# A change to a kernel

A Trainium2 kernel in raw Bass. Each change is traced through the code before it is run; then its result is given, and at the end why.

## The inputs

The reference program's inputs, by name, type and shape:

~~~text
x: float32 [6250, 128]
src: int32 [100000]
dst: int32 [100000]
edge_type_100: int32 [100000]
edge_type_8: int32 [100000]
L0_gnn_relation_embeds: float32 [100, 128]
L0_gnn_mlp_w1: float32 [128, 512]
L0_gnn_mlp_b1: float32 [512]
L0_gnn_mlp_w2: float32 [512, 128]
L0_gnn_mlp_b2: float32 [128]
L0_gnn_c_r: float32 [1, 128]
L0_gnn_W: float32 [128, 128]
L0_gnn_W_r: float32 [128, 128]
L0_gnn_a: float32 [384]
L1_gnn_weight: float32 [8, 128, 128]
L1_gnn_bias: float32 [128]
~~~

## The kernel

This version passes the check below. Parts that the changes do not touch are left out, as marked.

~~~python
from contextlib import ExitStack
import concourse.bass as bass
from concourse import mybir
ALU = mybir.AluOpType
ACT = mybir.ActivationFunctionType
ENG = mybir.EngineType
F32 = mybir.dt.float32
BF16 = mybir.dt.bfloat16
I32 = mybir.dt.int32
ds = bass.ds
P = 128
N, D = 6250, 128
NW = -(-N // P)
LASTN = N - (NW - 1) * P
E = 100000
EP, EC = 125, 800
R = 100
HID = 512
HK = HID // P
R8 = 8
F_DST, F_POS, F_SRC, F_TYPE, F_MSG, NF = 0, 1, 2, 3, 4, 5
C_A3, C_ONE, C_SRC, C_TYPE, ROW = 128, 129, 130, 131, 132
ACC = 130
T_S, TC, TS = 129, 229, 230
# ... lines 25 to 38 stand in the diff
KS = -(-BLOCKS_S // P)
TAIL = P * QB
TWO_PI_A = 6.28125
# ... lines 42 to 48 stand in the diff
        def sb(name, shape, dt=F32):
            return ctx.enter_context(nc.sbuf_tensor(name, shape, dt))
        def sem(name):
            return ctx.enter_context(nc.semaphore(name))
        def dram(name, shape, dt=F32):
            return nc.dram_tensor(name, shape, dt, kind="Internal").ap()
        bank = [ctx.enter_context(nc.psum_tensor(f"bank{i}", [P, 512], F32)) for i in range(8)]
# ... lines 56 to 60 left out
        iota_c = sb("iota_c", [P, P])
        iota_p = sb("iota_p", [P, 1])
        iota_cb = sb("iota_cb", [P, P], BF16)
        ident = sb("ident", [P, P])
# ... lines 65 to 75 stand in the diff
        rec = area[0:EP, 0:EC * NF].rearrange("p (c f) -> p c f", f=NF)
        edge_i = {k: column(n, I32) for n, k in enumerate(("src", "dst", "t100", "t8"))}
        hi_i = column(4, I32)
        hi = {"src": column(5, BF16)[:, 0:EC], "dst": column(5, BF16)[:, EC:2 * EC]}
        mask = column(6, BF16)[:, 0:EC]
        rank = column(7)
# ... lines 82 to 93 stand in the diff
        padded = sb("padded", [P, NW])
        junkw = sb("junkw", [P, NW])
# ... lines 96 to 106 left out
        xs = sb("xs", [P, NW, D])
        stats = sb("stats", [P, NW, 6])
# ... lines 109 to 111 left out
        ln_r = sb("ln_r", [P, NW])
        ln_b = sb("ln_b", [P, NW])
# ... lines 114 to 121 stand in the diff
        wsb = sb("wsb", [P, 2, P])
        emb_sb = sb("emb_sb", [R, D])
# ... lines 124 to 127 left out
        b1_sb = sb("b1_sb", [P, HK])
        b2_sb = sb("b2_sb", [P, 1])
# ... lines 130 to 140 stand in the diff
        rel_a = sb("rel_a", [P, 2, GA])
# ... lines 142 to 148 stand in the diff
        whole = early[:, (HK + 1) * R:(HK + 2) * R]
        oneT_a = sb("oneT_a", [P, 2, CB, P], BF16)
        ring = NW * ACC
        rows_a = area[:, ring:ring + HB * GA * ROW].rearrange("p (h j f) -> p h j f", h=HB, j=GA)
        rows_b = area[:, ring:ring + HB * CB * ROW].rearrange("p (h b q f) -> p h b q f", h=HB, b=GB, q=QB)
        onew_b = area[:, ring + HB * CB * ROW:ring + HB * CB * ROW + 2 * CB * P].rearrange(
            "p (h s e) -> p h s e", h=2, s=CB)
        msg_c = area[:, ring:ring + HC * GC * D].rearrange("p (g j d) -> p g j d", g=HC, j=GC)
        rel_b = sb("rel_b", [P, 2, GB, QB])
        junk_b = sb("junk_b", [P, CB, R], BF16)
        sel_b = sb("sel_b", [P, 2, CB])
# ... lines 160 to 165 stand in the diff
        msg_o = area[:, NW * ACC:NW * ACC + HR * R8 * D].rearrange("p (t c) -> p t c", t=HR)
        edges_in = sem("edges_in")
        weights_in = sem("weights_in")
# ... lines 169 to 171 left out
        vstep = sem("vstep")
        pstep = sem("pstep")
        counted = sem("counted")
# ... lines 175 to 177 left out
        table_out = sem("table_out")
        tables = sem("tables")
# ... lines 180 to 185 stand in the diff
        slot_out = sem("slot_out")
        tails_made = sem("tails_made")
# ... lines 188 to 191 left out
        hid_copied = sem("hid_copied")
        theta_done = sem("theta_done")
# ... lines 194 to 201 stand in the diff
        h_ready = sem("h_ready")
        h_turned = sem("h_turned")
# ... lines 204 to 211 left out
        a_one = [sem(f"a_one{h}") for h in range(2)]
        a_turned = [sem(f"a_turned{h}") for h in range(2)]
        a_oneT = [sem(f"a_oneT{h}") for h in range(2)]
# ... lines 215 to 218 left out
        b_one = [sem(f"b_one{h}") for h in range(2)]
        b_turned = [sem(f"b_turned{h}") for h in range(2)]
# ... lines 221 to 235 stand in the diff
        c_msg = [sem(f"c_msg{g}") for g in range(HC)]
        c_sum = [sem(f"c_sum{g}") for g in range(HC)]
        c_added = [sem(f"c_added{g}") for g in range(HC)]
        x_done = sem("x_done")
        out_done = sem("out_done")
        def entries(engine, side, which, first, count, top):
            _, values = nc.values_load_multi_w_load_instructions(
# ... lines 243 to 247 left out
        def since(eng, s, value):
            if not isinstance(value, int) or value > 0:
                eng.wait_ge(s, value)
        def turns(eng, count):
            def run(body):
                body(0)
                with eng.Fori(1, count) as i:
                    body(i)
            return run
        class Chain:
            def __init__(self, eng, s):
                self.eng, self.s, self.n, self.k = eng, s, 0, 0
            def link(self, ins):
# ... lines 261 to 266 stand in the diff
                    self.first, self.each, self.start = self.n, each, start
                    self.n = self.first + (i - start) * each
            def end(self, count):
                assert self.k == self.each, (self.k, self.each)
                self.n, self.k = self.first + (count - self.start) * self.each, 0
# ... lines 272 to 275 left out
        def _(sp):
# ... lines 277 to 280 left out
            sp.dma_start(wsb[:, 0, :], W).then_inc(weights_in, 16)
            sp.dma_start(wsb[:, 1, :], W_r).then_inc(weights_in, 16)
            sp.dma_start(emb_sb[:, :], emb).then_inc(weights_in, 16)
            sp.dma_start(w1_sb[:, :], w1).then_inc(weights_in, 16)
            sp.dma_start(w2_sb[:, :, :], w2.rearrange("(k p) n -> p k n", p=P)).then_inc(weights_in, 16)
            sp.dma_start(w8_sb[:, :, :], w8.rearrange("r p n -> p r n")).then_inc(weights_in, 16)
            with nc.allow_non_contiguous_dma(reason="short vectors turned onto the partitions"):
                sp.dma_start(b1_sb[:, :], b1.rearrange("(k p) -> p k", p=P)).then_inc(weights_in, 16)
# ... lines 289 to 304 stand in the diff
                sp.dma_start(tabi_d[s].rearrange("t (p k) -> p t k", p=P), wo_i[:, :, 0:k]).then_inc(table_out, 16)
                sp.wait_ge(table_out, 32 * (n + 1))
                sp.dma_start(tab_i[s][:, :], tabi_d[s]).then_inc(tables, 16)
                sp.dma_start(tab_w[s][:, :], tabw_d[s].rearrange("(o c) -> o c", o=1).to_broadcast([P, P * k])).then_inc(tables, 16)
            sp.wait_ge(tables, 64)
            sp.wait_ge(tails_out, 32)
            sp.wait_ge(recs_out, 1)
            @turns(sp, TURNS_A)
            def _(i):
                for k in range(HB):
                    since(sp, a_idx[k], i)
                    o = entries(ENG.SP, "d", 0, (i * HB + k) * GA, GA, E)
                    for j in range(GA):
                        sp.dma_start(rec_a[:, k, j, :], rec_d[ds(o[j], P), :]).then_inc(a_rec[k], 16)
            for k in range(HB):
                sp.wait_ge(a_sent[k], 16 * GA * TURNS_A)
            def load_rows(i, k):
                since(sp, b_sum[k], i)
                o = entries(ENG.SP, "s", 0, (i * HB + k) * GB, GB, E)
                for b in range(GB):
                    sp.dma_start(rows_b[:, k, b, :, :], rows_d[ds(o[b], P * QB), :].rearrange(
                        "(p q) f -> p q f", q=QB)).then_inc(b_rows[k], 16)
            @turns(sp, TURNS_B)
            def _(i):
                for k in range(HB):
                    load_rows(i, k)
            load_rows(TURNS_B, 0)
            msg_v = msg_d.rearrange("(w p r) d -> p w (r d)", p=P, r=R8)
# ... lines 333 to 340 stand in the diff
                for g in range(HC):
                    since(sp, c_msg[g], 16 * GC * i)
                    since(sp, c_one[g], i)
                    o = entries(ENG.SP, "d", 0, i * (GC * HC) + g * GC, GC, E)
                    for j in range(GC):
                        sp.dma_start(rec_c[:, g, j, :], rec_d[ds(o[j], P), :]).then_inc(c_rec[g], 16)
            sp.wait_ge(x_done, 1)
            sp.dma_start(out[0:(NW - 1) * P, :].rearrange("(w p) d -> p w d", p=P), xs[:, 0:NW - 1, :]).then_inc(out_done, 16)
# ... lines 349 to 351 left out
        def _(pool):
            steps = Chain(pool, pstep)
# ... lines 354 to 368 left out
                    nc.gpsimd.tensor_tensor(pos["src"][:, :], pos["src"][:, :], part[t % 2][:, :], ALU.add).then_inc(part_added, 1)
# ... lines 370 to 374 left out
            with pool.If(unsorted):
                pool.wait_ge(posd_made, 1)
                with pool.Fori(0, EC) as c:
                    nc.gpsimd.tensor_copy(idx_slot[:, :], pos_i[:, ds(c, 1)])
                    nc.gpsimd.tensor_copy(rec_slot[:, :], rec[:, ds(c, 1), :].rearrange("p c f -> p (c f)")).then_inc(pstep, 1)
                    pool.wait_ge(pstep, steps.k + 1 + c)
                    pool.sem_inc(held, 1)
# ... lines 382 to 385 left out
                    pool.sem_inc(held, 1)
            with pool.Else():
# ... lines 388 to 395 stand in the diff
                    pool.wait_ge(a_idx[k], i + 1)
                    pool.wait_ge(a_rows[k], i + 1)
                    pool.sem_inc(held, 1)
                    for j in range(GA):
                        nc.gpsimd.indirect_dma_start(
                            out=rows_d[0:E, :], out_offset=bass.IndirectOffsetOnAxis(ap=idx_a[:, k, j:j + 1], axis=0),
                            in_=rows_a[:, k, j, :], in_offset=None, bounds_check=E - 1,
                            oob_is_err=False).then_inc(a_sent[k], 16)
            @turns(pool, TURNS_B)
            def _(i):
                for k in range(HB):
                    p, n = k % 2, 2 * i + k // 2
# ... lines 408 to 416 stand in the diff
                for g in range(HC):
                    pool.wait_ge(c_rec[g], 16 * GC * (i + 1))
                    since(pool, c_sum[g], i)
                    pool.sem_inc(held, 1)
                    for j in range(GC):
                        nc.gpsimd.indirect_dma_start(
                            out=msg_c[:, g, j, :], out_offset=None, in_=msg_d[:, :],
                            in_offset=bass.IndirectOffsetOnAxis(ap=rec_c[:, g, j, F_MSG:F_MSG + 1].bitcast(I32), axis=0),
                            bounds_check=NW * P * R8 - 1, oob_is_err=False).then_inc(c_msg[g], 16)
        @block.vector
        def _(dve):
            v = nc.vector
            steps = Chain(dve, vstep)
# ... lines 430 to 454 stand in the diff
            link(v.tensor_reduce(falls[:, 0:1], mask[:, 0:EC - 1], mybir.AxisListType.X, ALU.add))
            link(v.tensor_scalar(nexthi[0:EP - 1, :], nexthi[0:EP - 1, :], 7, None, ALU.arith_shift_right))
# ... lines 457 to 469 stand in the diff
                link(v.tensor_tensor_scan(upto[k][:, :], tot[k][:, :], tot[k][:, :], 0.0, ALU.add, ALU.bypass))
                link(v.tensor_tensor(junkw[:, :], upto[k][:, :], tot[k][:, :], ALU.subtract))
                link(v.tensor_tensor(base[k][:, :], bank[n][0:EP, 64:64 + NW], junkw[0:EP, :], ALU.add))
            v.tensor_scalar(unsorted_i[:, :], bank[0][0:1, 128:129], 1.0, None, ALU.min).then_inc(flag_i, 1)
            for n, (s, k, size, kk, off) in enumerate((("d", "dst", P, KD, 0), ("s", "src", P * QB, KS, KD))):
# ... lines 475 to 481 left out
                for c in range(kk):
                    number = chunk_no[:, off + c:off + c + 1]
                    link(v.tensor_scalar(junkw[:, :], cumblk[:, :], number, 0.0, ALU.is_le, ALU.add,
                                         accum_out=wcol[:, c:c + 1]))
# ... lines 486 to 507 left out
            def norm(n):
# ... lines 509 to 514 left out
                v.tensor_scalar(ln_v[:, :], ln_v[:, :], 1e-5, None, ALU.add).then_inc(var_ready, 1)
                dve.wait_ge(std_ready, n)
# ... lines 517 to 538 stand in the diff
                                    ALU.subtract).then_inc(rest_mid, 1)
                def lower(t):
                    dve.wait_ge(mid, i * HR + t + 1)
                    v.tensor_tensor(part_of_table(i * HR + t, 2), rest[:, t, 0:TC], part_of_table(i * HR + t, 1),
                                    ALU.subtract).then_inc(low, 1)
# ... lines 544 to 554 stand in the diff
            dve.wait_ge(part_added, NW)
            v.tensor_copy(rec[:, :, F_POS], pos["src"][:, :])
            v.tensor_copy(rec[:, :, F_SRC], edge_i["src"][:, :])
            v.tensor_copy(rec[:, :, F_TYPE], edge_i["t100"][:, :])
            v.scalar_tensor_tensor(rec[:, :, F_MSG].bitcast(I32), edge_i["src"][:, :], float(R8), edge_i["t8"][:, :],
                                   ALU.mult, ALU.add).then_inc(recs_made, 1)
            dve.wait_ge(flag_i, 1)
# ... lines 562 to 567 stand in the diff
                            lambda: v.tensor_tensor_scan(rank[:, :], mask[:, :], mask[:, :], base["dst"][:, ds(b, 1)],
                                                         ALU.add, ALU.max),
                            lambda: v.tensor_tensor(part[0][:, :], mask[:, :], rank[:, :], ALU.mult),
                            lambda: v.tensor_tensor(pos["dst"][:, :], pos["dst"][:, :], part[0][:, :], ALU.add))):
                        make().then_inc(posd_step, 1)
                        dve.wait_ge(posd_step, 4 * b + t + 1)
                v.tensor_copy(pos_i[:, :], pos["dst"][:, :]).then_inc(posd_made, 1)
            dve.wait_ge(tables, 64)
            @turns(dve, TURNS_A)
            def _(i):
                steps.turn(i, 3 * HB)
                for k in range(HB):
                    p, n = k % 2, 2 * i + k // 2
                    dve.wait_ge(a_rec[k], 16 * GA * (i + 1))
                    link(v.tensor_tensor(rel_a[:, p, :], rec_a[:, k, :, F_DST],
                                         tab_w["d"][:, ds((i * HB + k) * GA, GA)], ALU.subtract))
                    since(dve, a_turned[p], n)
                    for j in range(GA):
                        last = v.tensor_scalar(one_a[:, p, j, :], iota_cb[:, :], rel_a[:, p, j:j + 1], None, ALU.is_equal)
                    last.then_inc(a_one[p], 1)
                    link(v.scalar_tensor_tensor(q_a[:, p, :], rel_a[:, p, :], -127.0, rel_a[:, p, :], ALU.add, ALU.mult))
                    link(v.tensor_scalar(m_a[:, p, :], q_a[:, p, :], 0.0, OUT, ALU.is_gt, ALU.mult))
                    since(dve, a_sent[k], 16 * GA * i)
                    v.tensor_copy(rows_a[:, k, :, C_SRC:ROW], rec_a[:, k, :, F_SRC:F_TYPE + 1])
                    v.tensor_tensor(idx_a[:, k, :], m_a[:, p, :], rec_a[:, k, :, F_POS], ALU.add).then_inc(a_idx[k], 1)
            steps.end(TURNS_A)
            def one_hot(i, k):
                p, n = k % 2, 2 * i + k // 2
                dve.wait_ge(b_rows[k], 16 * GB * (i + 1))
# ... lines 597 to 610 stand in the diff
                                                  ALU.is_equal, ALU.mult, accum_out=sel_b[:, p, s:s + 1])
# ... lines 612 to 619 stand in the diff
                since(dve, b_added[(k - 1) % 2], 2 * i + (k + 1) // 2)
                for b in range(GB):
                    here = acc[:, ds(w[b], 1), :].rearrange("p o c -> p (o c)")
                    ins = v.tensor_tensor(here, here, bank[6 + k % 2][:, b * ACC:(b + 1) * ACC], ALU.add)
                    if b < GB - 1:
                        link(ins)
                ins.then_inc(b_added[k % 2], 1)
# ... lines 627 to 633 stand in the diff
                    if k:
                        add_sums(i, k - 1)
                    elif not isinstance(i, int):
                        add_sums(i - 1, HB - 1)
# ... lines 638 to 640 left out
            link(v.tensor_scalar(ln_d[:, :], acc[:, :, C_ONE], 0.0, 1e-12, ALU.is_equal, ALU.mult))
            link(v.tensor_tensor(ln_d[:, :], ln_d[:, :], acc[:, :, C_ONE], ALU.add))
# ... lines 643 to 659 stand in the diff
            def _(i):
                for t in range(HR + 1):
                    if t < HR:
                        dve.wait_ge(h_turned, NW + i * HR + t + 1)
                        v.tensor_copy(hT[:, t, :], bank[t % 2][:, 0:P]).then_inc(hT_ready, 1)
# ... lines 665 to 672 stand in the diff
                for g in range(HC):
                    dve.wait_ge(c_rec[g], 16 * GC * (i + 1))
# ... lines 675 to 677 left out
                    for j in range(GC):
                        last = v.tensor_scalar(one_c[:, g, j, :], iota_c[:, :], rel_c[:, g, j:j + 1], None, ALU.is_equal)
                    last.then_inc(c_one[g], 1)
                for g in range(HC):
# ... lines 682 to 686 left out
                    v.sem_inc(c_added[g], 1)
            steps.end(TURNS_C)
            v.sem_inc(x_done, 1)
# ... lines 690 to 695 stand in the diff
            for k in range(HK):
                s.activation(hidT[:, k, :], bank[5][:, k * R:(k + 1) * R], ACT.Relu, bias=b1_sb[:, k:k + 1])
            s.copy(wa[:, :], bank[6][:, 0:3]).then_inc(hid_copied, 1)
            act.wait_ge(angle, 1)
            s.activation(whole[:, :], th[:, :], ACT.Sin).then_inc(cosine, 1)
            def norm_turn(n, t, i):
                since(act, h_turned, (n - 1) * NW + i * HR)
                w = i * HR + t
                s.activation(h_t[:, t, :], xs[:, ds(w, 1), :].rearrange("p o d -> p (o d)"), ACT.Relu,
                             bias=ln_b[:, ds(w, 1)], scale=ln_r[:, ds(w, 1)]).then_inc(h_ready, 1)
# ... lines 706 to 709 left out
            def _(i):
                for t in range(HR):
                    norm_turn(1, t, i)
                for t in range(HR + 2):
                    if t < HR:
                        act.wait_ge(h_turned, i * HR + t + 1)
                        s.copy(hT[:, t, :], bank[t % 2][:, 0:P]).then_inc(hT_ready, 1)
                    if 1 <= t <= HR:
                        act.wait_ge(dense, i * HR + t)
                        s.copy(part_of_table(i * HR + t - 1, 0), bank[2 + (t - 1) % 4][:, 0:TC]).then_inc(high, 1)
                    if t >= 2:
                        act.wait_ge(rest_mid, i * HR + t - 1)
                        s.copy(part_of_table(i * HR + t - 2, 1), rest[:, t - 2, 0:TC]).then_inc(mid, 1)
# ... lines 723 to 729 left out
            def _(i):
                for pair in range(0, HB, 2):
                    for k in (pair, pair + 1):
                        copy_turned(a_turned, a_got, a_oneT, k % 2, 2 * i + k // 2, GA)
                    for k in (pair, pair + 1):
                        p, n = k % 2, 2 * i + k // 2
# ... lines 736 to 743 stand in the diff
            def _(i):
# ... lines 745 to 757 stand in the diff
            @turns(act, NW // HR)
            def _(i):
# ... lines 760 to 768 stand in the diff
            def mm(o, l, r, start=True, stop=True):
                return t_.matmul(o, l, r, start=start, stop=stop)
            pe.wait_ge(consts, 2)
            pe.wait_ge(weights_in, 16 * 11)
            t_.transpose(bank[4][:, 0:P], wsb[:, 0, :], ident[:, :])
            t_.transpose(bank[4][:, P:2 * P], wsb[:, 1, :], ident[:, :])
            t_.transpose(bank[4][:, 2 * P:2 * P + R], emb_sb[:, :], ident[0:R, 0:R]).then_inc(weightsT, 1)
# ... lines 776 to 799 left out
            def _(i):
                for t in range(HR + 1):
                    if t < HR:
                        turn_features(1, i, t)
                    if t >= 1:
                        pe.wait_ge(hT_ready, i * HR + t)
                        since(pe, rest_mid, i * HR + max(t - 4, 0))
                        to = bank[2 + (t - 1) % 4][:, 0:TC]
                        mm(to, hT[:, t - 1, :], rhs1[:, 0:TC], True, False)
# ... lines 809 to 825 stand in the diff
                        pe.wait_ge(a_oneT[p], n + 1)
# ... lines 827 to 833 stand in the diff
                        last.then_inc(a_got[p], 1)
            def src_scores(i, k):
                p, n = k % 2, 2 * i + k // 2
                w = entries(ENG.PE, "s", 1, (i * HB + k) * GB, GB, NW - 1)
                pe.wait_ge(b_oneT[p], n + 1)
                since(pe, b_lr[p], n)
                for j in range(CB):
                    to = bank[2 + 2 * p + j // 4][:, (j % 4) * R:(j % 4 + 1) * R]
                    for c in range(3):
                        last = mm(to, oneT_a[:, p, j, :],
                                  table[:, ds(w[j // QB], 1), c, T_S:TC].rearrange("p o c -> p (o c)"), c == 0, c == 2)
# ... lines 845 to 858 stand in the diff
                    src_scores(i, k)
                    if k:
# ... lines 861 to 871 stand in the diff
                    if t < HR:
# ... lines 873 to 886 stand in the diff
                    pe.wait_ge(c_one[g], i + 1)
                    pe.wait_ge(c_msg[g], 16 * GC * (i + 1))
                    since(pe, c_added[g], i)
                    for j in range(GC):
                        last = mm(bank[g][:, j * D:(j + 1) * D], one_c[:, g, j, :], msg_c[:, g, j, :])
                    last.then_inc(c_sum[g], 1)
# ... lines 893 to 910 left out
~~~

## The check

Each version is built for the chip and then run in the instruction-level simulator with its race detector on. The run must end, and the outputs must be finite and agree with the reference within bounds. A version can fail by a data race, a semaphore race, a deadlock, NaN or inf, wrong values, a read of memory that it has not written, or a refusal by the build. The simulator fills memory that was never written with NaN and refuses most reads of bytes that still belong to an earlier tile.

## Change 1, to the kernel above

~~~diff
--- before.py
+++ after.py
@@ -25,14 +25,14 @@
 FAR = 1.0e6
 OUT = 1048576.0
 HB = 4
-GA = 6
+GA = 4
 TURNS_A = -(-(-(-E // P) + NW) // (HB * GA))
 CHUNKS_D = TURNS_A * HB * GA
 QB, GB = 4, 2
 CB = QB * GB
 TURNS_B = -(-(-(-E // (P * QB)) + NW) // (HB * GB))
 BLOCKS_S = TURNS_B * HB * GB + GB
-GC, HC = 4, 3
+GC, HC = 4, 4
 TURNS_C = CHUNKS_D // (GC * HC)
 assert TURNS_C * GC * HC == CHUNKS_D
 KD = -(-CHUNKS_D // P)
@@ -42,7 +42,7 @@
 TWO_PI_B = 0.0019350051879882812
 TWO_PI_C = 6.283185307179586 - TWO_PI_A - TWO_PI_B
 PI = 3.1415925
-EXP_TOP = -88.7225
+TOP = 3.4028234e38
 ROUND = 12582912.0
 def build(nc, x, src, dst, t100, t8, emb, w1, b1, w2, b2, c_r, W, W_r, a, w8, bias, out):
     with ExitStack() as ctx:
@@ -65,11 +65,10 @@
         identb = sb("identb", [P, P], BF16)
         before = sb("before", [P, P])
         ones = sb("ones", [P, P])
-        ones3 = sb("ones3", [3, P], BF16)
         far = sb("far", [P, QB * ROW])
         farrec = sb("farrec", [P, QB * NF])
         chunk_no = sb("chunk_no", [P, KD + KS])
-        area = sb("area", [P, EC * (NF + 13)])
+        area = sb("area", [P, EC * (NF + 13) + 16])
         def column(n, dt=F32):
             view = area[0:EP, EC * (NF + n):EC * (NF + n + 1)]
             return view if dt == F32 else view.bitcast(dt)
@@ -82,12 +81,15 @@
         part = [column(8), column(9)]
         pos = {"src": column(10), "dst": column(11)}
         pos_i = column(12, I32)
+        unread = [column(n, BF16)[:, f:f + EC] for n in (7, 8, 9, 12) for f in (0, EC)]
         nexthi = sb("nexthi", [EP, 1], I32)
         nexthif = sb("nexthif", [EP, 1])
         cnt = {k: sb(f"cnt_{k}", [EP, NW]) for k in ("src", "dst")}
         tot = {k: sb(f"tot_{k}", [P, NW]) for k in ("src", "dst")}
         upto = {k: sb(f"upto_{k}", [P, NW]) for k in ("src", "dst")}
         base = {k: sb(f"base_{k}", [EP, NW]) for k in ("src", "dst")}
+        signs = sb("signs", [EP, NW + 1])
+        halves = sb("halves", [EP, NW])
         nblk = sb("nblk", [P, NW])
         nblk_i = sb("nblk_i", [P, NW], I32)
         cumblk = sb("cumblk", [P, NW])
@@ -114,8 +116,9 @@
         HR = 7
         h_t = sb("h_t", [P, HR, D])
         hT = sb("hT", [P, HR, P])
-        rest = area[:, 0:HR * TS].rearrange("p (t c) -> p t c", t=HR)
+        rest = area[:, EC * (NF + 11):EC * (NF + 11) + HR * TS].rearrange("p (t c) -> p t c", t=HR)
         table = sb("table", [P, NW, 3, TS], BF16)
+        signs_out = table[0:EP, :, :, :].rearrange("p w k c -> p (w k c)")[:, 0:HR * EC].rearrange("p (t c) -> p t c", t=HR)
         acc = area[:, 0:NW * ACC].rearrange("p (w c) -> p w c", c=ACC)
         rinv = sb("rinv", [P, NW])
         ez = area[:, NW * ACC:NW * ACC + HR * D].rearrange("p (t c) -> p t c", t=HR)
@@ -130,11 +133,10 @@
         cr_sb = sb("cr_sb", [P, 1])
         a_sb = sb("a_sb", [P, 3])
         w8_sb = sb("w8_sb", [P, R8, P])
-        bias_sb = sb("bias_sb", [1, P])
-        bias3 = sb("bias3", [1, 3, P], BF16)
-        biasr = sb("biasr", [1, 2, P])
-        biasm = sb("biasm", [3, R8, P], BF16)
+        bias_sb = sb("bias_sb", [P, P])
         wa = sb("wa", [P, 3])
+        xn = area[:, NW * ACC + HR * D:NW * ACC + 2 * HR * D].rearrange("p (t c) -> p t c", t=HR)
+        xn_stats = sb("xn_stats", [P, HR, 6])
         rhs1 = sb("rhs1", [P, TS])
         crow = sb("crow", [1, TS])
         rec_a = sb("rec_a", [P, HB, GA, NF])
@@ -142,7 +144,7 @@
         q_a = sb("q_a", [P, 2, GA])
         m_a = sb("m_a", [P, 2, GA])
         idx_a = sb("idx_a", [P, HB, GA], I32)
-        one_a = sb("one_a", [P, 2, CB, P], BF16)
+        one_a = sb("one_a", [P, HB, CB, P], BF16)
         early = one_a[:, :, :, :].rearrange("p h s e -> p (h s e)").bitcast(F32)
         hidT = early[:, 0:HK * R].rearrange("p (k r) -> p k r", k=HK)
         th = early[:, HK * R:(HK + 1) * R]
@@ -160,6 +162,7 @@
         sc_b = sb("sc_b", [P, 2, CB])
         lr_b = sb("lr_b", [P, 2, CB])
         wg_b = sb("wg_b", [P, 2, CB])
+        cap_b = sb("cap_b", [P, 2, CB])
         rec_c = sb("rec_c", [P, HC, GC, NF])
         rel_c = sb("rel_c", [P, HC, GC])
         one_c = onehots[:, :].rearrange("p (g j e) -> p g j e", g=HC, j=GC)
@@ -180,6 +183,10 @@
         recs_made = sem("recs_made")
         posd_made = sem("posd_made")
         posd_step = sem("posd_step")
+        posd_cleared = sem("posd_cleared")
+        signs_made = sem("signs_made")
+        halves_made = sem("halves_made")
+        hi_made = sem("hi_made")
         part_made = sem("part_made")
         part_added = sem("part_added")
         recs_out = sem("recs_out")
@@ -194,8 +201,6 @@
         angle = sem("angle")
         cosine = sem("cosine")
         rhs_ready = sem("rhs_ready")
-        bias_split = sem("bias_split")
-        bias_in = sem("bias_in")
         var_ready = sem("var_ready")
         std_ready = sem("std_ready")
         ln_ready = sem("ln_ready")
@@ -221,15 +226,20 @@
         b_oneT = [sem(f"b_oneT{h}") for h in range(2)]
         b_got = [sem(f"b_got{h}") for h in range(2)]
         b_lr = [sem(f"b_lr{h}") for h in range(2)]
+        b_cap = [sem(f"b_cap{h}") for h in range(2)]
         b_wg = [sem(f"b_wg{h}") for h in range(2)]
         held = sem("held")
-        b_onew = [sem(f"b_onew{h}") for h in range(2)]
+        b_onew = [sem(f"b_onew{h}") for h in range(HB)]
         b_sum = [sem(f"b_sum{h}") for h in range(HB)]
         b_added = [sem(f"b_added{h}") for h in range(2)]
         z_ready = sem("z_ready")
         z_exp = sem("z_exp")
+        z_down = sem("z_down")
+        x_new = sem("x_new")
+        x_kept = sem("x_kept")
         msg_done = sem("msg_done")
-        msg_half = [sem("msg_half0"), sem("msg_half1")]
+        msg_sum = sem("msg_sum")
+        msg_ready = sem("msg_ready")
         msg_out = sem("msg_out")
         c_rec = [sem(f"c_rec{g}") for g in range(HC)]
         c_one = [sem(f"c_one{g}") for g in range(HC)]
@@ -261,6 +271,12 @@
                 ins.then_inc(self.s, 1)
                 self.k += 1
                 self.eng.wait_ge(self.s, self.n + self.k)
+            def put(self, ins):
+                ins.then_inc(self.s, 1)
+                self.k += 1
+                return self.n + self.k
+            def after(self, value):
+                self.eng.wait_ge(self.s, value)
             def turn(self, i, each, start=1):
                 self.n, self.k = self.n + self.k, 0
                 if not isinstance(i, int):
@@ -289,16 +305,13 @@
                 sp.dma_start(b2_sb[:, :], b2.rearrange("(p o) -> p o", o=1)).then_inc(weights_in, 16)
                 sp.dma_start(cr_sb[:, :], c_r.rearrange("o p -> p o")).then_inc(weights_in, 16)
                 sp.dma_start(a_sb[:, :], a.rearrange("(k p) -> p k", p=P)).then_inc(weights_in, 16)
-            sp.dma_start(bias_sb[:, :], bias.rearrange("(o n) -> o n", o=1)).then_inc(weights_in, 16)
+            sp.dma_start(bias_sb[:, :], bias.rearrange("(o n) -> o n", o=1).to_broadcast([P, P])).then_inc(weights_in, 16)
             sp.dma_start(xs[:, 0:NW - 1, :], x[0:(NW - 1) * P, :].rearrange("(w p) d -> p w d", p=P)).then_inc(x_in, 16)
             sp.wait_ge(consts, 1)
             sp.dma_start(xs[0:LASTN, NW - 1, :], x[(NW - 1) * P:N, :]).then_inc(x_in, 16)
             sp.wait_ge(tails_made, 1)
             sp.dma_start(rows_d[E:E + TAIL, :].rearrange("(p q) f -> p (q f)", p=P), far[:, :]).then_inc(tails_out, 16)
             sp.dma_start(rec_d[E:E + TAIL, :].rearrange("(p q) f -> p (q f)", p=P), farrec[:, :]).then_inc(tails_out, 16)
-            sp.wait_ge(bias_split, 1)
-            for k in range(3):
-                sp.dma_start(biasm[k:k + 1, :, :], bias3[0:1, k:k + 1, :].to_broadcast([1, R8, P])).then_inc(bias_in, 16)
             for n, (s, k) in enumerate((("d", KD), ("s", KS))):
                 sp.wait_ge(table_made, n + 1)
                 sp.dma_start(tabw_d[s].rearrange("(p k) -> p k", p=P), w128[:, 0:k]).then_inc(table_out, 16)
@@ -333,8 +346,7 @@
             @turns(sp, NW // HR)
             def _(i):
                 for t in range(HR):
-                    sp.wait_ge(msg_half[0], i * HR + t + 1)
-                    sp.wait_ge(msg_half[1], i * HR + t + 1)
+                    sp.wait_ge(msg_ready, i * HR + t + 1)
                     sp.dma_start(msg_v[:, ds(i * HR + t, 1), :], msg_o[:, t:t + 1, :]).then_inc(msg_out, 16)
             @turns(sp, TURNS_C)
             def _(i):
@@ -388,8 +400,8 @@
                 pool.dma_start(rec_d[0:E, :].rearrange("(p c) f -> p (c f)", p=EP),
                                rec[:, :, :].rearrange("p c f -> p (c f)")).then_inc(slot_out, 16)
                 pool.wait_ge(slot_out, 16)
-            nc.gpsimd.memset(rows_a[:, :, :, C_ONE], 1.0)
-            nc.gpsimd.memset(acc[:, :, :], 0.0).then_inc(recs_out, 1)
+            nc.gpsimd.memset(rows_a[:, :, :, C_ONE], 1.0).then_inc(recs_out, 1)
+            nc.gpsimd.memset(acc[:, :, :], 0.0)
             @turns(pool, TURNS_A)
             def _(i):
                 for k in range(HB):
@@ -408,9 +420,12 @@
                     slot, used = before2(k, i)
                     since(pool, b_sum[slot], used)
                     pool.wait_ge(b_wg[p], n + 1)
-                    nc.gpsimd.tensor_tensor(onew_b[:, p, :, :], one_a[:, p, :, :],
-                                            wg_b[:, p, :].unsqueeze(2).to_broadcast([P, CB, P]),
-                                            ALU.mult).then_inc(b_onew[p], 1)
+                    pool.sem_inc(held, 1)
+                    nc.gpsimd.tensor_scalar(cap_b[:, p, :], wg_b[:, p, :], TOP, None, ALU.min).then_inc(b_cap[p], 1)
+                    pool.wait_ge(b_cap[p], n + 1)
+                    nc.gpsimd.tensor_tensor(onew_b[:, p, :, :], one_a[:, k, :, :],
+                                            cap_b[:, p, :].unsqueeze(2).to_broadcast([P, CB, P]),
+                                            ALU.mult).then_inc(b_onew[k], 1)
             pool.wait_ge(msg_out, 16 * NW)
             @turns(pool, TURNS_C)
             def _(i):
@@ -430,25 +445,20 @@
             link = steps.link
             v.memset(xs[:, NW - 1, :], 0.0).then_inc(consts, 1)
             v.memset(ones[:, :], 1.0)
-            v.memset(ones3[:, :], 1.0)
             v.memset(crow[:, :], 0.0)
             v.memset(rhs1[:, TC:TS], 0.0)
-            v.memset(pos["dst"][:, :], -1.0)
+            v.memset(signs[:, NW:NW + 1], -float(EC))
             link(v.memset(falls[:, :], 0.0))
             dve.wait_ge(iotas, 4)
+            v.tensor_scalar(halves[:, :], iota_c[0:EP, 0:NW], -1.0, 0.5, ALU.mult, ALU.add).then_inc(halves_made, 1)
             v.tensor_scalar(before[:, :], iota_c[:, :], iota_p[:, 0:1], None, ALU.is_gt)
             v.tensor_scalar(ident[:, :], iota_c[:, :], iota_p[:, 0:1], None, ALU.is_equal)
             v.tensor_scalar(identb[:, :], iota_c[:, :], iota_p[:, 0:1], None, ALU.is_equal)
             v.tensor_copy(iota_cb[:, :], iota_c[:, :]).then_inc(consts, 1)
-            dve.wait_ge(weights_in, 16 * 11)
-            link(v.tensor_copy(bias3[:, 0, :], bias_sb[:, :]))
-            link(v.tensor_tensor(biasr[:, 0, :], bias_sb[:, :], bias3[:, 0, :], ALU.subtract))
-            link(v.tensor_copy(bias3[:, 1, :], biasr[:, 0, :]))
-            link(v.tensor_tensor(biasr[:, 1, :], biasr[:, 0, :], bias3[:, 1, :], ALU.subtract))
-            v.tensor_copy(bias3[:, 2, :], biasr[:, 1, :]).then_inc(bias_split, 1)
             dve.wait_ge(edges_in, 16 * 5)
             link(v.tensor_scalar(hi_i[:, :], edge_i["dst"][:, :], 7, None, ALU.arith_shift_right))
-            link(v.tensor_copy(hi["dst"][:, :], hi_i[:, :]))
+            v.tensor_copy(hi["dst"][:, :], hi_i[:, :]).then_inc(hi_made, 1)
+            dve.wait_ge(hi_made, 1)
             link(v.tensor_scalar(hi_i[:, :], edge_i["src"][:, :], 7, None, ALU.arith_shift_right))
             link(v.tensor_copy(hi["src"][:, :], hi_i[:, :]))
             link(v.tensor_tensor(mask[:, 0:EC - 1], hi["dst"][:, 0:EC - 1], hi["dst"][:, 1:EC], ALU.is_gt))
@@ -457,13 +467,16 @@
             link(v.tensor_copy(nexthif[0:EP - 1, :], nexthi[0:EP - 1, :]))
             link(v.tensor_tensor(falls[0:EP - 1, 1:2], hi["dst"][0:EP - 1, EC - 1:EC], nexthif[0:EP - 1, :], ALU.is_gt))
             link(v.tensor_tensor(fall[:, :], falls[:, 0:1], falls[:, 1:2], ALU.add))
-            for k in ("dst", "src"):
-                with dve.Fori(0, NW) as b:
-                    steps.turn(b, 1, 0)
-                    link(v.tensor_scalar(mask[:, :], hi[k][:, :], iota_c[0:EP, ds(b, 1)], 0.0, ALU.is_equal, ALU.add,
-                                         accum_out=cnt[k][:, ds(b, 1)]))
-                steps.end(NW)
-            v.sem_inc(counted, 1)
+            with dve.Fori(0, NW // HR) as i:
+                steps.turn(i, 1, 0)
+                for t in range(HR):
+                    last = v.tensor_scalar(unread[t], hi["src"][:, :], iota_c[0:EP, ds(i * HR + t, 1)], 0.0,
+                                           ALU.is_equal, ALU.add, accum_out=cnt["src"][:, ds(i * HR + t, 1)])
+                link(last)
+            steps.end(NW // HR)
+            dve.wait_ge(signs_made, NW // HR)
+            link(v.tensor_tensor(cnt["dst"][:, :], signs[:, 0:NW], signs[:, 1:NW + 1], ALU.subtract))
+            v.tensor_scalar(cnt["dst"][:, :], cnt["dst"][:, :], 0.5, None, ALU.mult).then_inc(counted, 1)
             dve.wait_ge(totals, 1)
             for n, k in enumerate(("dst", "src")):
                 link(v.tensor_copy(tot[k][:, :], bank[n][:, 0:NW]))
@@ -517,22 +530,27 @@
                 link(v.reciprocal(ln_r[:, :], ln_d[:, :]))
                 v.scalar_tensor_tensor(ln_b[:, :], ln_m[:, :], -0.5, ln_r[:, :], ALU.mult, ALU.mult).then_inc(ln_ready, 1)
             dve.wait_ge(x_in, 32)
-            with dve.Fori(0, NW) as w:
-                steps.turn(w, 1, 0)
-                link(v.bn_stats(stats[:, ds(w, 1), :].rearrange("p o s -> p (o s)"),
-                                xs[:, ds(w, 1), :].rearrange("p o d -> p (o d)")))
-            steps.end(NW)
+            with dve.Fori(0, NW // HR) as i:
+                steps.turn(i, 1, 0)
+                for t in range(HR):
+                    last = v.bn_stats(stats[:, ds(i * HR + t, 1), :].rearrange("p o s -> p (o s)"),
+                                      xs[:, ds(i * HR + t, 1), :].rearrange("p o d -> p (o d)"))
+                link(last)
+            steps.end(NW // HR)
             norm(1)
             @turns(dve, NW // HR)
             def _(i):
-                def place(t):
-                    b = i * HR + t
-                    link(v.tensor_scalar(mask[:, :], hi["src"][:, :], iota_c[0:EP, ds(b, 1)], None, ALU.is_equal))
-                    link(v.tensor_tensor_scan(rank[:, :], mask[:, :], mask[:, :], base["src"][:, ds(b, 1)],
-                                              ALU.add, ALU.max))
+                def mark(t):
+                    return steps.put(v.tensor_scalar(mask[:, :], hi["src"][:, :], iota_c[0:EP, ds(i * HR + t, 1)], None,
+                                                     ALU.is_equal))
+                def scan(t, marked):
+                    steps.after(marked)
+                    return steps.put(v.tensor_tensor_scan(rank[:, :], mask[:, :], mask[:, :],
+                                                          base["src"][:, ds(i * HR + t, 1)], ALU.add, ALU.max))
+                def pick(t, scanned):
                     since(dve, part_added, i * HR + max(t - 1, 0))
+                    steps.after(scanned)
                     v.tensor_tensor(part[t % 2][:, :], mask[:, :], rank[:, :], ALU.mult).then_inc(part_made, 1)
-                    dve.wait_ge(part_made, b + 1)
                 def middle(t):
                     dve.wait_ge(high, i * HR + t + 1)
                     v.tensor_tensor(rest[:, t, 0:TC], bank[2 + t % 4][:, 0:TC], part_of_table(i * HR + t, 0),
@@ -544,11 +562,16 @@
                 steps.turn(i, 2 * HR)
                 for t in range(HR + 2):
                     if t < HR:
-                        place(t)
+                        since(dve, part_made, i * HR + t)
+                        marked = mark(t)
                     if 1 <= t <= HR:
                         middle(t - 1)
+                    if t < HR:
+                        scanned = scan(t, marked)
                     if t >= 2:
                         lower(t - 2)
+                    if t < HR:
+                        pick(t, scanned)
             steps.end(NW // HR)
             dve.wait_ge(low, NW)
             v.tensor_copy(rec[:, :, F_DST], edge_i["dst"][:, :])
@@ -562,6 +585,8 @@
             unsorted = nc.values_load(unsorted_i[0:1, 0:1], engines=[ENG.DVE], min_val=0, max_val=1,
                                       skip_runtime_bounds_check_because="the flag is clamped to 0..1")
             with dve.If(unsorted):
+                v.memset(pos["dst"][:, :], -1.0).then_inc(posd_cleared, 1)
+                dve.wait_ge(posd_cleared, 1)
                 with dve.Fori(0, NW) as b:
                     for t, make in enumerate((
                             lambda: v.tensor_scalar(mask[:, :], hi["dst"][:, :], iota_c[0:EP, ds(b, 1)], None, ALU.is_equal),
@@ -597,14 +622,15 @@
                 link(v.tensor_tensor(rel_b[:, p, :, :], rows_b[:, k, :, :, C_SRC],
                                      tab_w["s"][:, ds((i * HB + k) * GB, GB)].unsqueeze(2).to_broadcast([P, GB, QB]),
                                      ALU.subtract))
-                since(dve, b_onew[p], n)
+                since(dve, b_onew[k], i)
                 for s in range(CB):
-                    last = v.tensor_scalar(one_a[:, p, s, :], iota_cb[:, :], rel_b[:, p, s // QB, s % QB:s % QB + 1],
+                    last = v.tensor_scalar(one_a[:, k, s, :], iota_cb[:, :], rel_b[:, p, s // QB, s % QB:s % QB + 1],
                                            None, ALU.is_equal)
                 last.then_inc(b_one[p], 1)
             def score(i, k):
                 p, n = k % 2, 2 * i + k // 2
                 dve.wait_ge(b_got[p], n + 1)
+                since(dve, b_wg[p], n)
                 for s in range(CB):
                     last = v.scalar_tensor_tensor(junk_b[:, s, :], iota_c[:, 0:R], rows_b[:, k, s // QB, s % QB, C_TYPE:ROW],
                                                   bank[2 + 2 * p + s // 4][:, (s % 4) * R:(s % 4 + 1) * R],
@@ -612,8 +638,7 @@
                 link(last)
                 link(v.tensor_tensor(sc_b[:, p, :], sel_b[:, p, :],
                                      rows_b[:, k, :, :, C_A3].rearrange("p b q -> p (b q)"), ALU.add))
-                link(v.scalar_tensor_tensor(lr_b[:, p, :], sc_b[:, p, :], 0.2, sc_b[:, p, :], ALU.mult, ALU.max))
-                v.tensor_scalar(lr_b[:, p, :], lr_b[:, p, :], EXP_TOP, None, ALU.max).then_inc(b_lr[p], 1)
+                v.scalar_tensor_tensor(lr_b[:, p, :], sc_b[:, p, :], 0.2, sc_b[:, p, :], ALU.mult, ALU.max).then_inc(b_lr[p], 1)
             def add_sums(i, k):
                 w = entries(ENG.DVE, "s", 1, (i * HB + k) * GB, GB, NW - 1)
                 dve.wait_ge(b_sum[k], i + 1)
@@ -627,7 +652,7 @@
             one_hot(0, 0)
             @turns(dve, TURNS_B)
             def _(i):
-                steps.turn(i, HB * (3 + GB))
+                steps.turn(i, HB * (2 + GB))
                 for k in range(HB):
                     one_hot(i + (k + 1) // HB, (k + 1) % HB)
                     score(i, k)
@@ -643,17 +668,20 @@
             link(v.reciprocal(rinv[:, :], ln_d[:, :]))
             @turns(dve, NW // HR)
             def _(i):
-                steps.turn(i, 3 + HR)
-                z = acc[:, ds(i * HR, HR), 0:D]
-                xw = xs[:, ds(i * HR, HR), :]
-                link(v.tensor_tensor(z, z, rinv[:, ds(i * HR, HR)].unsqueeze(2).to_broadcast([P, HR, D]), ALU.mult))
-                v.tensor_scalar(ez[:, :, :], z, 0.0, None, ALU.min).then_inc(z_ready, 1)
-                link(v.scalar_tensor_tensor(xw, z, 0.0, xw, ALU.max, ALU.add))
+                steps.turn(i, 5)
+                w = ds(i * HR, HR)
+                z, xw = acc[:, w, 0:D], xs[:, w, :]
+                link(v.tensor_tensor(z, z, rinv[:, w].unsqueeze(2).to_broadcast([P, HR, D]), ALU.mult))
+                v.sem_inc(z_ready, 1)
+                since(dve, x_kept, i)
+                link(v.scalar_tensor_tensor(xn[:, :, :], z, 0.0, xw, ALU.max, ALU.add))
                 dve.wait_ge(z_exp, i + 1)
-                link(v.scalar_tensor_tensor(xw, ez[:, :, :], -1.0, xw, ALU.add, ALU.add))
+                link(v.scalar_tensor_tensor(xn[:, :, :], ez[:, :, :], -1.0, xn[:, :, :], ALU.add, ALU.add))
+                v.sem_inc(x_new, 1)
                 for t in range(HR):
-                    link(v.bn_stats(stats[:, ds(i * HR + t, 1), :].rearrange("p o s -> p (o s)"),
-                                    xs[:, ds(i * HR + t, 1), :].rearrange("p o d -> p (o d)")))
+                    last = v.bn_stats(xn_stats[:, t, :], xn[:, t, :])
+                link(last)
+                link(v.tensor_copy(stats[:, w, :], xn_stats[:, :, :]))
             steps.end(NW // HR)
             norm(2)
             @turns(dve, NW // HR)
@@ -665,8 +693,12 @@
                     if t >= 1:
                         dve.wait_ge(msg_done, i * HR + t)
                         since(dve, msg_out, 16 * HR * i)
-                        v.tensor_scalar(msg_o[:, t - 1, 512:1024], bank[3 + 2 * ((t - 1) % 3)][:, :], 0.0, None,
-                                        ALU.max).then_inc(msg_half[1], 1)
+                        for c in range(2):
+                            last = v.tensor_tensor(
+                                msg_o[:, t - 1, c * 512:(c + 1) * 512].rearrange("p (r d) -> p r d", d=D),
+                                bank[2 + 2 * ((t - 1) % 3) + c][:, :].rearrange("p (r d) -> p r d", d=D),
+                                bias_sb[:, :].unsqueeze(1).to_broadcast([P, 4, D]), ALU.add)
+                        last.then_inc(msg_sum, 1)
             @turns(dve, TURNS_C)
             def _(i):
                 steps.turn(i, HC * (1 + GC))
@@ -690,6 +722,15 @@
         @block.scalar
         def _(act):
             s = nc.scalar
+            act.wait_ge(halves_made, 1)
+            act.wait_ge(hi_made, 1)
+            @turns(act, NW // HR)
+            def _(i):
+                since(act, signs_made, i)
+                for t in range(HR):
+                    last = s.activation(signs_out[:, t, :], hi["dst"][:, :], ACT.Sign, bias=halves[:, ds(i * HR + t, 1)],
+                                        accum_out=signs[:, ds(i * HR + t, 1)])
+                last.then_inc(signs_made, 1)
             act.wait_ge(weightsT, 1)
             s.copy(wT[:, :], bank[4][:, 0:2 * P + R]).then_inc(wT_copied, 1)
             act.wait_ge(hid_done, 1)
@@ -736,8 +777,8 @@
                         act.wait_ge(a_got[p], n + 1)
                         since(act, a_sent[k], 16 * GA * i)
                         for b in range(2):
-                            last = s.copy(rows_a[:, k, 3 * b:3 * b + 3, 0:T_S],
-                                          bank[2 + 2 * p + b][:, 0:3 * T_S].rearrange("p (j c) -> p j c", j=3))
+                            last = s.copy(rows_a[:, k, 2 * b:2 * b + 2, 0:T_S],
+                                          bank[2 + 2 * p + b][:, 0:2 * T_S].rearrange("p (j c) -> p j c", j=2))
                         last.then_inc(a_rows[k], 1)
             copy_turned(b_turned, b_got, b_oneT, 0, 0, CB)
             @turns(act, TURNS_B)
@@ -745,13 +786,18 @@
                 for k in range(HB):
                     p, n = k % 2, 2 * i + k // 2
                     act.wait_ge(b_lr[p], n + 1)
-                    since(act, b_onew[p], n)
+                    since(act, b_cap[p], n)
                     s.activation(wg_b[:, p, :], lr_b[:, p, :], ACT.Exp, scale=-1.0).then_inc(b_wg[p], 1)
                     copy_turned(b_turned, b_got, b_oneT, (k + 1) % 2, 2 * i + (k + 1) // 2, CB)
             @turns(act, NW // HR)
             def _(i):
                 act.wait_ge(z_ready, i + 1)
-                s.activation(ez[:, :, :], ez[:, :, :], ACT.Exp).then_inc(z_exp, 1)
+                since(act, x_new, i)
+                s.activation(ez[:, :, :], acc[:, ds(i * HR, HR), 0:D], ACT.Relu, scale=-1.0).then_inc(z_down, 1)
+                act.wait_ge(z_down, i + 1)
+                s.activation(ez[:, :, :], ez[:, :, :], ACT.Exp, scale=-1.0).then_inc(z_exp, 1)
+                act.wait_ge(x_new, i + 1)
+                s.copy(xs[:, ds(i * HR, HR), :], xn[:, :, :]).then_inc(x_kept, 1)
             act.wait_ge(var_ready, 2)
             s.activation(ln_d[:, :], ln_v[:, :], ACT.Sqrt).then_inc(std_ready, 1)
             act.wait_ge(ln_ready, 2)
@@ -760,9 +806,8 @@
                 for t in range(HR):
                     norm_turn(2, t, i)
                 for t in range(HR):
-                    act.wait_ge(msg_done, i * HR + t + 1)
-                    since(act, msg_out, 16 * HR * i)
-                    s.activation(msg_o[:, t, 0:512], bank[2 + 2 * (t % 3)][:, :], ACT.Relu).then_inc(msg_half[0], 1)
+                    act.wait_ge(msg_sum, i * HR + t + 1)
+                    s.activation(msg_o[:, t, :], msg_o[:, t, :], ACT.Relu).then_inc(msg_ready, 1)
         @block.tensor
         def _(pe):
             t_ = nc.tensor
@@ -809,17 +854,17 @@
                         mm(to, ones[0:1, :], crow[:, 0:TC], False, True).then_inc(dense, 1)
             pe.wait_ge(low, NW)
             pe.wait_ge(tables, 64)
-            def turn_one_hot(one, ready, turned, p, n, chunks):
+            def turn_one_hot(one, ready, turned, slot, p, n, chunks):
                 pe.wait_ge(one[p], n + 1)
                 since(pe, ready[p], n)
                 for j in range(chunks):
-                    last = t_.transpose(bank[p][:, :].bitcast(BF16)[:, j * P:(j + 1) * P], one_a[:, p, j, :], identb[:, :])
+                    last = t_.transpose(bank[p][:, :].bitcast(BF16)[:, j * P:(j + 1) * P], one_a[:, slot, j, :], identb[:, :])
                 last.then_inc(turned[p], 1)
             @turns(pe, TURNS_A)
             def _(i):
                 for pair in range(0, HB, 2):
                     for k in (pair, pair + 1):
-                        turn_one_hot(a_one, a_oneT, a_turned, k % 2, 2 * i + k // 2, GA)
+                        turn_one_hot(a_one, a_oneT, a_turned, k % 2, k % 2, 2 * i + k // 2, GA)
                     for k in (pair, pair + 1):
                         p, n = k % 2, 2 * i + k // 2
                         w = entries(ENG.PE, "d", 1, (i * HB + k) * GA, GA, NW - 1)
@@ -827,7 +872,7 @@
                         slot, used = before2(k, i)
                         since(pe, a_rows[slot], used)
                         for j in range(GA):
-                            to = bank[2 + 2 * p + j // 3][:, (j % 3) * T_S:(j % 3 + 1) * T_S]
+                            to = bank[2 + 2 * p + j // 2][:, (j % 2) * T_S:(j % 2 + 1) * T_S]
                             for c in range(3):
                                 last = mm(to, oneT_a[:, p, j, :], table[:, ds(w[j], 1), c, 0:T_S].rearrange(
                                     "p o c -> p (o c)"), c == 0, c == 2)
@@ -845,14 +890,14 @@
                 last.then_inc(b_got[p], 1)
             def weighted_sums(i, k):
                 p, n = k % 2, 2 * i + k // 2
-                pe.wait_ge(b_onew[p], n + 1)
+                pe.wait_ge(b_onew[k], i + 1)
                 since(pe, b_added[p], n)
                 for b in range(GB):
                     for q in range(QB):
                         last = mm(bank[6 + p][:, b * ACC:(b + 1) * ACC], onew_b[:, p, b * QB + q, :],
                                   rows_b[:, k, b, q, 0:ACC], q == 0, q == QB - 1)
                 last.then_inc(b_sum[k], 1)
-            turn_one_hot(b_one, b_oneT, b_turned, 0, 0, CB)
+            turn_one_hot(b_one, b_oneT, b_turned, 0, 0, 0, CB)
             @turns(pe, TURNS_B)
             def _(i):
                 for k in range(HB):
@@ -861,11 +906,9 @@
                         weighted_sums(i, k - 1)
                     elif not isinstance(i, int):
                         weighted_sums(i - 1, HB - 1)
-                    turn_one_hot(b_one, b_oneT, b_turned, (k + 1) % 2, 2 * i + (k + 1) // 2, CB)
+                    turn_one_hot(b_one, b_oneT, b_turned, (k + 1) % HB, (k + 1) % 2, 2 * i + (k + 1) // 2, CB)
             weighted_sums(TURNS_B - 1, HB - 1)
-            pe.wait_ge(bias_in, 16 * 3)
             w8v = w8_sb[:, :, :].rearrange("p r n -> p (r n)")
-            bmv = biasm[:, :, :].rearrange("k r n -> k (r n)")
             @turns(pe, NW // HR)
             def _(i):
                 for t in range(HR + 1):
@@ -873,14 +916,11 @@
                         turn_features(2, i, t)
                     if t >= 1:
                         pe.wait_ge(hT_ready, NW + i * HR + t)
+                        since(pe, msg_sum, i * HR + max(t - 3, 0))
                         for c in range(2):
-                            since(pe, msg_half[c], i * HR + max(t - 3, 0))
-                            to = bank[2 + 2 * ((t - 1) % 3) + c][:, :]
-                            mm(to, hT[:, t - 1, :], w8v[:, c * 512:(c + 1) * 512], True, False)
-                            last = mm(to, ones3[:, :], bmv[:, c * 512:(c + 1) * 512], False, True)
+                            last = mm(bank[2 + 2 * ((t - 1) % 3) + c][:, :], hT[:, t - 1, :], w8v[:, c * 512:(c + 1) * 512])
                         last.then_inc(msg_done, 1)
-            pe.wait_ge(msg_half[0], NW)
-            pe.wait_ge(msg_half[1], NW)
+            pe.wait_ge(msg_sum, NW)
             @turns(pe, TURNS_C)
             def _(i):
                 for g in range(HC):
~~~

### Trace

1. Hunks in order.
- Constants: GA 6→4, HC 3→4, EXP_TOP replaced by TOP.
- Buffers: `ones3`, `bias3`, `biasr`, `biasm` go. `area` gains 16 columns. `unread`, `signs`, `halves`, `signs_out`, `xn`, `xn_stats`, `cap_b` are new. `rest` moves. `one_a` has HB slots. `bias_sb` is [P, P].
- Semaphores: `b_onew` per k; new `hi_made`, `signs_made`, `b_cap`, `x_new`, `x_kept`, `msg_sum`, `msg_ready` and others. Chain gains `put` and `after`.
- SP: broadcast bias load; message stores wait on `msg_ready`.
- Pool: `recs_out` moves before the `acc` memset; a min enters phase B.
- DVE: the dst count comes from signs; the placement loop is reordered; the `pos["dst"]` memset moves into the If; the new-x and message stages change.
- ACT: Sign loop, ELU by Relu and Exp, message Relu.
- PE: slots, GA packing, no bias matmul.

2. Counts. 782+49=831 chunks; TURNS_A=ceil(831/16)=52, CHUNKS_D=832, TURNS_C=832/16=52, so the assert holds. KD=7. Phase A packs `bank[2 + 2 * p + j // 2]` with 2·129=258 columns, banks 2..5, and ACT copies `2 * b:2 * b + 2` from the same places. Phase C uses banks 0..3 with 4·128=512 columns each. Bank 3's last reader is the DVE message add, covered by `pe.wait_ge(msg_sum, NW)`; banks 0 and 1 are covered through `hT_ready`.

3. Layout of `area`, in fp32 columns. `rest` is 12800..14410 of 14416, over columns 11 and 12 (`pos["dst"]`, `pos_i`). `acc` is 0..6370, `rows_b` 6370..10594, `onew_b` to 12642, `msg_o` to 13538, `msg_c` to 8418. Could `rest` destroy a prepared `pos["dst"]`? Its memset of -1 now stands inside `dve.If(unsorted)`, after `dve.wait_ge(low, NW)`, and `posd_cleared` is waited on. `low` counts the last reads of `rest`, and `mid` stands before it, so ACT has read too.

4. `unread[0..6]` are bf16 halves of columns 7, 8, 9 and the first half of 12: rank, parts and `pos_i`, all written later by DVE. `unread[t]` is reused only after `link(last)`, and DVE is strict FIFO, so the earlier six are done.

5. Dst count. `halves[b]` = 0.5-b, so Sign(hi+0.5-b) is +1 for hi≥b and -1 otherwise, never 0. `signs[b]-signs[b+1]` is twice the number with hi=b; for b=48 the neighbour is the memset -800, the sum when no hi reaches 49. ACT waits `halves_made` and `hi_made`; DVE waits `signs_made` ≥ 7. `signs_out` holds 5600 of the table's 33810 columns; each trip waits `signs_made` ≥ i, and ACT's later table writes follow its waits on `angle` and `var_ready`, which DVE posts after waiting `signs_made` ≥ 7, with DVE's `low` writes after its own wait. Could ACT starve PE here? `hi_made` needs only the edges and iotas, so no cycle. `hi_i` is overwritten only after the `hi_made` wait.

6. Placement. For t=0..6: `mark` waits `part_made` ≥ i·7+t, so the last reader of mask and rank is done; `scan` waits the mark's count; `pick` waits the scan's. That is two puts per t, 14 = `2 * HR`. `part[t % 2]` at t=1 was last used at t=5 of the earlier trip; the wait of i·7 covers it. At t=4, 7i+3 covers t=2. Does moving `pick` after `lower` close a cycle? `lower(t-2)` needs ACT's mid, which needs `middle(t-2)`, issued one step earlier; ACT also wants dense(t-1), whose PE bank wait lags four steps. No cycle.

7. `recs_out` now precedes `memset(acc)`. Could DVE add before the zeroing? `add_sums` waits `b_sum`, from PE after `b_onew`, which Pool posts on a multiply behind the memset. The Trainium skill's GPSIMD page warns that consecutive Pool instructions are no barrier between cores, but each core runs its own share in order and an instruction completes only when all eight have finished, so the multiply's completion covers the memset. SP's early phase A loads touch `rec_a`, not `acc`. The ones in `rows_a` carry the increment.

8. Phase B, four slots. `one_hot` at (i,k) waits `b_onew[k]` ≥ i, the multiply that read the slot a turn before; that multiply follows the PE transpose through `b_got`, `b_lr` and `b_wg`. The last call, one_hot(31,0), waits `b_onew[0]`=31, met by trip 30. Phase A uses slots k%2 on both DVE and PE; SP's wait for every `a_sent` separates the phases. The larger `one_a` leaves `early` on the same bytes, 600 of 2048 columns.

9. `cap_b[p]` is written after `b_wg[p]` ≥ n+1 and read after `b_cap[p]` ≥ n+1. Its reuse follows `since(pool, b_sum[slot], used)`, past the old multiply. `wg_b` waits `b_cap` ≥ n on ACT; `lr_b` waits `b_wg` ≥ n on DVE. Exp may give inf for a score below about -443 after the clamp is gone; on a chip the min turns it into FLT_MAX before the 0 in the one-hot multiplies it, so no 0·inf. Links per k: rel, sel, sc, one add = 4 = 2+GB.

10. ELU. Relu(-z), then exp(-that), is exp(min(z,0)); xn = max(z,0)+x+exp-1. `ez` reuse waits `x_new` ≥ i; `xn` reuse waits `x_kept` ≥ i; ACT's copy to `xs` waits `x_new` ≥ i+1, after DVE's reading. Five links match `turn(i, 5)`. Who covers the seventh copy? No wait names `x_kept`=7, but ACT is strict FIFO: the Sqrt posting `std_ready` completes after it, DVE's norm waits `std_ready`, and ACT waits `ln_ready` before `norm_turn(2)` reads `xs`. The same chain frees `xn` and `ez` before `msg_o` overlays them.

11. Messages. `bias_sb` on DVE: the direct `weights_in` wait left with the removed block, but `msg_done` comes from PE, which waited 16·11, and there are still eleven loads. One PSUM input plus one SBUF input is legal. PE waits `msg_sum` ≥ 7i+max(t-3,0): at t=4, bank pair 2 needs message 0 added, count 1; at t=1 of trip i, everything earlier. `msg_o` is rewritten after `msg_out`. ACT's Relu waits `msg_sum`; SP waits `msg_ready`. The bias is added before Relu, as before. Other DVE readers of weights lie in left-out lines.

12. Space. Removed: 256+768+1024+2048 = 4096 bytes, equal to the growth of `one_a`. The other visible growth is below 1 KiB. `onehots`, which `one_c` splits by HC·GC=16, is defined in left-out lines, whether as its own 8192 bytes or as a buffer shared with the weights; the sum cannot be formed. If its width were fixed at 1536, `one_c` would have 96 columns against `iota_c`'s 128; the printed lines do not show it.

13. Weighing: no fault on the printed lines. The riskiest new access is `xs` being copied by ACT with the last `x_kept` unwaited, closed by `act.wait_ge(ln_ready, 2)` behind the Sqrt. What remains is the unseen width and space of `onehots`. The forecast is a pass.

Verdict before the run: it passes the check (chance of passing: 76 in 100).

### Result

The version passed the check.

## Why change 1 passed

A near version failed with a data race:

~~~text
RaceCondition: Single-core race (core 0)
READ(stats) without proper synchronization with prior op WRITE(stats) which is DVE instruction #5004, but this READ is only synchronized with DVE instructions through #5003.
Prior Instruction I-2890 : DVE TensorCopy out=[dt.float32@stats_set:R[DVE_tmp_2895][[294, 128], [1, 42]]] in=[dt.float32@xn_stats_set:[[42, 128], [1, 42]]] 
Current Instruction I-2899 : DVE TensorTensor out=[dt.float32@ln_d_set:[[49, 128], [1, 49]]] in=[dt.float32@stats_set+1:[[294, 128], [6, 49]], dt.float32@stats_set+4:[[294, 128], [6, 49]]] op=AluOpType.subtract  update:S[vstep]++1
  Fil
~~~

From that version to this one:

~~~diff
--- before.py
+++ after.py
@@ -669,5 +669,5 @@
             @turns(dve, NW // HR)
             def _(i):
-                steps.turn(i, 4)
+                steps.turn(i, 5)
                 w = ds(i * HR, HR)
                 z, xw = acc[:, w, 0:D], xs[:, w, :]
@@ -682,5 +682,5 @@
                     last = v.bn_stats(xn_stats[:, t, :], xn[:, t, :])
                 link(last)
-                v.tensor_copy(stats[:, w, :], xn_stats[:, :, :])
+                link(v.tensor_copy(stats[:, w, :], xn_stats[:, :, :]))
             steps.end(NW // HR)
             norm(2)
~~~

The place that the near version breaks is the new path of the statistics. Each trip writes `xn_stats` with seven `bn_stats` and moves them by `link(v.tensor_copy(stats[:, w, :], xn_stats[:, :, :]))`; after `steps.end(NW // HR)`, `norm(2)` reads `stats` on the same engine. `link` gives the copy a `vstep` increment and makes DVE wait for it, so the last trip's copy has finished before the read. The count agrees: z, two `xn` steps, the last `bn_stats` and the copy are five, as in `steps.turn(i, 5)`.

The near version left the copy bare with `steps.turn(i, 4)`. Its message names the pair: DVE TensorCopy I-2890, instruction #5004, writes `stats`; TensorTensor I-2899 reads it for `ln_d`, synchronized only through #5003. In earlier trips a later linked instruction covers the bare copy; likely only the last copy is exposed.

The rule that decides: a DVE read needs a wait or an explicit drain that covers the DVE write. The Trainium skill's VectorE page supports it: the DRAIN does not make a same-engine read after a write safe, and a reader may see the tail stale. The near version on a chip: not run.

The trace in hindsight. The forecast was right. Step 10 decided it, by "Five links match `turn(i, 5)`", recounted as five. It did not say that the fifth is the copy into `stats` that `norm(2)` reads, and step 13 named the `x_kept` path as riskiest instead; the near run shows the copy is one that breaks. Recounted: `area` ends at 14416 and `rest` at 14410, phase B has 31 turns, 4096 bytes leave and `one_a` grows by 4096, eleven weight loads remain. Steps 11 and 12 rested partly on left-out lines; the pass settles, for the check, the width and space of `onehots` and the other readers of weights.

To carry over. When statistics are staged in a second buffer and copied back on VectorE, check that the copy, or a later compute instruction of VectorE, carries an increment that is waited for before the next reader, or that an explicit drain stands between, above all after the loop's last trip, and that the chain's per-trip count includes the copy if it is linked.
